# A change to a kernel

A Trainium2 kernel in raw Bass. Each change is traced through the code before it is run; then its result is given, and at the end why.

## The kernel

This version passes the check below. Parts that the changes do not touch are left out, as marked.

~~~python
from contextlib import ExitStack
import concourse.bass as bass
from concourse import mybir
F32 = mybir.dt.float32
F32R = mybir.dt.float32r
BF16 = mybir.dt.bfloat16
U8 = mybir.dt.uint8
U32 = mybir.dt.uint32
I32 = mybir.dt.int32
ALU = mybir.AluOpType
ACT = mybir.ActivationFunctionType
AX_X = mybir.AxisListType.X
P = 128
BIG = float(2 ** 100)
EPS = 1e-5
def xattn_moe_kernel(nc, x, ctx_in, masks_in, Wq, Wk, Wv, Wo, bq_bk, bv, bo,
                     router_w, router_b, expert_w, expert_b, out):
    B, T, D = x.shape
    S = ctx_in.shape[3]
    E = router_w.shape[1]
    H = 16
    DK = D // H
    SCALE = 1.0 / float(DK) ** 0.5
    KC = D // P
    TH = T // P
    G = 4
    NQ = H // G
    NP = TH * 2
    NF = 8
    NT = B * TH
    M0 = 8
    FB = (0, 5, B)
    NSP = [(FB[p + 1] - FB[p]) * TH for p in range(2)]
    NBP = [n + E - 1 for n in NSP]
    NB = sum(NBP)
    HR = 20
    CW = D + 4
    C_GATE, C_ID, C_MEAN, C_DEV = D, D + 1, D + 2, D + 3
    NS = max(NSP)
    CAPR = P + NS * P
    U0 = CAPR // P
    es = ExitStack()
    bias_d = nc.dram_tensor("expert_bias_parts", [2, E, D], F32).ap()
    rows_d = [nc.dram_tensor(f"rows_by_expert_{p}", [E * CAPR, CW], F32).ap() for p in range(2)]
    out_rows = out.rearrange("b t d -> (b t) d")
    with es:
        def sb(name, shape, dt=F32):
            return es.enter_context(nc.sbuf_tensor(name, shape, dt))
        def sem(name):
            return es.enter_context(nc.semaphore(name))
        identf = sb("identf", [P, P])
        identb = sb("identb", [P, P], BF16)
        idm = sb("idm", [P, S], BF16)
        sel = sb("sel", [P, M0, S], BF16)
        ind8 = sb("ind8", [P, 8])
        ind = sb("ind", [P, 2])
        iota8 = sb("iota8", [P, E])
        mhalf = sb("mhalf", [P, TH])
        w_nat = sb("w_nat", [P, 4, KC, D])
        ew = sb("ew", [P, KC, E, D])
        r_nat = sb("r_nat", [P, KC, E])
        bqk = sb("bqk", [P, 2, KC])
        bv_b = sb("bv_b", [P, D])
        bo_b = sb("bo_b", [P, D])
        rb_b = sb("rb_b", [P, E])
        eb = sb("eb", [E, D])
        am8 = sb("am8", [P, T + B], U8)
        amf = sb("amf", [P, T], BF16)
        kpf = sb("kpf", [P, B])
        xr = sb("xr", [P, NT, CW])
        ctxs = sb("ctxs", [P, B, KC, S])
        st1 = sb("st1", [P, TH, 6])
        mv1 = sb("mv1", [P, TH, 2])
        rs1 = sb("rs1", [P, TH])
        ve1 = sb("ve1", [P, TH])
        xn = sb("xn", [P, TH, D])
        xT = sb("xT", [P, KC, T])
        qH = sb("qH", [P, 3, KC, T], F32R)
        qL = sb("qL", [P, 3, KC, T], F32R)
        kH = sb("kH", [P, KC, S], F32R)
        kL = sb("kL", [P, 2, KC, S])
        kbH = sb("kbH", [P, 3, KC, 2, S], F32R)
        kbL = sb("kbL", [P, 3, KC, 2, S], F32R)
        va = sb("va", [S, 3, H, 2, DK])
        nm = sb("nm", [P, 2, TH, KC, M0], BF16)
        tT = sb("tT", [P, B, KC, T], BF16)
        mg = sb("mg", [P, TH])
        mr = sb("mr", [P, TH])
        nanf = sb("nanf", [P, 2, TH])
        pr = sb("pr", [S, 2 * NP // 2, KC, T])
        ou = sb("ou", [P, H // G, T])
        rd = sb("rd", [P, TH, H])
        on = sb("on", [P, TH, D])
        oT = sb("oT", [P, KC, T])
        st2 = sb("st2", [P, TH, 6])
        rs2 = sb("rs2", [P, NT])
        nb2 = sb("nb2", [P, NT])
        ve2 = sb("ve2", [P, TH])
        hT = sb("hT", [P, KC, T])
        utri = sb("utri", [P, P], BF16)
        onesb = sb("onesb", [P, P], BF16)
        bo3 = sb("bo3", [P, D], BF16)
        bor = sb("bor", [P, 2, D])
        tri8 = sb("tri8", [P, E, E])
        j128 = sb("j128", [P, E, NS])
        jblk = sb("jblk", [P, NBP[0]])
        jrow = sb("jrow", [P, NBP[0]])
        zer = sb("zer", [P, CW])
        oh = sb("oh", [P, NT, E], BF16)
        cum = sb("cum", [P, NT + 2, E], BF16)
        tot = sb("tot", [P, E])
        cmpn = sb("cmpn", [P, E, NS])
        nblk = sb("nblk", [P, E])
        trin = sb("trin", [P, E, E])
        endb = sb("endb", [P, E])
        first = sb("first", [P, E])
        rk = sb("rk", [P, TH, E])
        slot = sb("slot", [P, NT], U32)
        done = sb("done", [P, NBP[0], E + 1])
        mine = sb("mine", [P, NBP[0], E])
        place = sb("place", [P, NBP[0], E])
        bef = sb("bef", [P, NBP[0]])
        be = sb("be", [P, 2, 20], I32)
        ra = sb("ra", [P, 2, 20], I32)
        hb = sb("hb", [P, HR, CW])
        ob = sb("ob", [P, HR, D])
        ebs = sb("ebs", [E, 2, D], F32R)
        ebp = sb("ebp", [P, E, D], F32R)
        oner = sb("oner", [P, P], F32R)
        warm = sb("warm", [P, 512], BF16)
        bT = sb("bT", [P, 3, KC, P])
        lg = sb("lg", [P, TH, E])
        mx8 = sb("mx8", [P, TH, 8])
        ix8 = sb("ix8", [P, TH, 8], U32)
        ixf = sb("ixf", [P, TH])
        lc = sb("lc", [P, TH, E])
        le = sb("le", [P, TH, E])
        sm = sb("sm", [P, TH])
        ps = [es.enter_context(nc.psum_tensor(f"ps{i}", [P, 512], F32)) for i in range(8)]
        TR, PJ, OV = ps[0], ps[1], ps[7]
        SC = ps[2:6]
        RT = ps[6]
        RTk = RT[:, :].rearrange("p (k t) -> p k t", k=KC)
        TRk = TR[:, :].rearrange("p (k t) -> p k t", k=KC)
        PJk = PJ[:, :].rearrange("p (k t) -> p k t", k=KC)
        OVg = OV[:, :].rearrange("p (g t) -> p g t", g=2)
        def tile_row(r):
            return slice(32 * r, 32 * r + 32)
        NCONST = 12
        NLATE = 12
        S_ = {}
        def s(name):
            if name not in S_:
                S_[name] = sem(name)
            return S_[name]
        for n in ("d_w0 d_w1 d_w2 d_w3 d_e d_bqk d_mk d_bv d_bias d_z0 d_z1 d_c0 d_c1 d_sc0 d_sc1 d_ebs d_ebp "
                  "c_pool c_late c_ebp c_warm c_dve a_T a_mk a_kbH a_kbL "
                  "g_r1 g_r2 p_xT p_q p_k p_v p_st p_pv p_mx p_T p_ot p_on p_op p_hT p_lg "
                  "a_tT a_xT a_qH a_kH a_exp a_oT a_hT a_hn a_le "
                  "v_ve1 v_xn v_qL v_kL v_va v_mx v_on v_x1 v_ve2 v_nb v_lc v_oh "
                  "a_ov g_bo p_rk v_slot v_be a_eb v_eb p_bT a_bT a_ob p_by v_by "
                  "dve").split() + [f"d_x{b}" for b in range(B)] + [f"d_hb{i}" for i in range(HR)] + [f"d_o{i}" for i in range(HR)]:
            s(n)
        block = es.enter_context(nc.Block())
        ITER = range(-1, B)
        def phase(b):
            return int(b >= FB[1])
        def phase_of_block(j):
            return int(j >= NBP[0])
        def place_in_cum(t):
            return t + phase(t // TH)
        def hidden_bank(b):
            return PJk if B - 3 <= b < B - 1 else TRk
        TURN = [SC[0][:, 0:D], SC[1][:, 0:D]]
        PROD = [SC[2][:, 0:D], SC[3][:, 0:D], OV[:, 0:D]]
        def tiles(b):
            return slice(TH * b, TH * b + TH)
        @block.sync
        def _(sp):
            def load(b):
                sp.dma_start(xr[:, tiles(b), 0:D], x[b].rearrange("(h p) d -> p h d", p=P)).then_inc(s(f"d_x{b}"), 16)
            load(0)
            sp.dma_start(ctxs[:, 0, :, :], ctx_in[:, 0, :, :]).then_inc(s("d_c0"), 16)
            sp.dma_start(bqk[:, :, :], bq_bk).then_inc(s("d_bqk"), 16)
            sp.dma_start(am8[:, :], masks_in).then_inc(s("d_mk"), 16)
            load(1)
            sp.dma_start(bv_b[:, :], bv.partition_broadcast(P)).then_inc(s("d_bv"), 16)
            sp.dma_start(rb_b[:, :], router_b.partition_broadcast(P)).then_inc(s("d_bias"), 16)
            sp.dma_start(eb[:, :], expert_b).then_inc(s("d_bias"), 16)
            sp.dma_start(r_nat[:, :, :], router_w.rearrange("(k p) e -> p k e", p=P)).then_inc(s("d_bias"), 16)
            for n in range(3):
                sp.dma_start(bo_b[32 * n:32 * n + 1, :], bo.rearrange("(o d) -> o d", o=1)).then_inc(s("d_bias"), 16)
            sp.wait_ge(s("d_w2"), 16)
            for b in range(2, B):
                load(b)
            for k in range(KC):
                sp.dma_start(ew[:, k, :, :], expert_w.rearrange("e (k p) d -> k p e d", p=P)[k]).then_inc(s("d_e"), 16)
            sp.wait_ge(s("c_dve"), 3)
            zeros = zer[:, :].unsqueeze(1).to_broadcast([P, E, CW])
            sp.dma_start(rows_d[0].rearrange("(e r) d -> r e d", e=E)[0:P], zeros).then_inc(s("d_z0"), 16)
            sp.wait_ge(s("a_eb"), 1)
            sp.wait_ge(s("v_eb"), 1)
            sp.dma_start(bias_d.rearrange("n e d -> e n d"), ebs[:, :, :].bitcast(F32)).then_inc(s("d_ebs"), 16)
            sp.wait_ge(s("d_ebs"), 16)
            sp.wait_ge(s("c_ebp"), 2 + E // 2)
            for n in range(2):
                sp.dma_start(ebp[n:n + 1, :, :].bitcast(F32), bias_d[n:n + 1]).then_inc(s("d_ebp"), 16)
            sp.dma_start(rows_d[1].rearrange("(e r) d -> r e d", e=E)[0:P], zeros).then_inc(s("d_z1"), 16)
            rows = {}
            def load_addresses(p, n):
                some = range(n, min(n + 4, NBP[p]))
                _, values = nc.values_load_multi_w_load_instructions(
                    ra[0:1, p, some.start:some.stop], (mybir.EngineType.SP,), min_val=0, max_val=E * CAPR - P,
                    skip_runtime_bounds_check_because="a block starts at most CAPR - P rows into its expert's range")
                rows.update(zip(some, values))
            def load_block(j):
                p = phase_of_block(j)
                n = j - NBP[0] * p
                if n % 4 == 0 and n:
                    load_addresses(p, n)
                if j >= HR:
                    sp.wait_ge(s(f"d_o{j % HR}"), 16 * (j // HR))
                sp.dma_start(hb[:, j % HR, :], rows_d[p][bass.ds(rows[n], P), :]).then_inc(s(f"d_hb{j % HR}"), 16)
            for p in range(2):
                sp.wait_ge(s("v_be"), 2 * p + 1)
                load_addresses(p, 0)
                sp.wait_ge(s(f"d_z{p}"), 16)
                sp.wait_ge(s(f"d_sc{p}"), 16 * NSP[p])
                for j in range(NBP[p]):
                    load_block(NBP[0] * p + j)
            for i in range(HR):
                sp.wait_ge(s(f"d_o{i}"), 16 * len([j for j in range(NB) if j % HR == i]))
        @block.gpsimd
        def _(pool):
            c = s("c_pool")
            pool.memset(identf[:, :], 0.0).then_inc(c, 1)
            pool.memset(identb[:, :], 0.0).then_inc(c, 1)
            pool.memset(idm[:, :], 0.0).then_inc(c, 1)
            pool.memset(ind8[:, :], 1.0).then_inc(c, 1)
            pool.memset(mhalf[:, :], -0.5).then_inc(c, 1)
            pool.wait_ge(c, 5)
            for m in (identf, identb):
                pool.affine_select(out=m[:, :], in_=m[:, :], compare_op=ALU.not_equal, fill=1.0,
                                   base=0, pattern=[[-1, P]], channel_multiplier=1).then_inc(c, 1)
            pool.affine_select(out=idm[:, :], in_=idm[:, :], compare_op=ALU.not_equal, fill=1.0,
                               base=-M0, pattern=[[-1, S]], channel_multiplier=1).then_inc(c, 1)
            pool.affine_select(out=ind8[:, :], in_=ind8[:, :], compare_op=ALU.is_ge, fill=0.0,
                               base=0, pattern=[[-DK, 8]], channel_multiplier=1).then_inc(c, 1)
            pool.wait_ge(c, 9)
            pool.tensor_copy(sel[:, :, :], idm[:, :].unsqueeze(1).to_broadcast([P, M0, S])).then_inc(c, 1)
            pool.affine_select(out=ind8[:, :], in_=ind8[:, :], compare_op=ALU.is_ge, fill=0.0,
                               base=DK - 1, pattern=[[DK, 8]], channel_multiplier=-1).then_inc(c, 1)
            pool.wait_ge(c, 10)
            pool.affine_select(out=sel[:, :, :], in_=sel[:, :, :], compare_op=ALU.not_equal, fill=1.0,
                               base=0, pattern=[[-1, M0], [0, S]], channel_multiplier=1).then_inc(c, 1)
            def late_constants():
                n = s("c_late")
                pool.iota(iota8[:, :], pattern=[[1, E]], base=0, channel_multiplier=0,
                          allow_small_or_imprecise_dtypes=True).then_inc(n, 1)
                pool.memset(utri[:, :], 1.0).then_inc(n, 1)
                pool.memset(tri8[:, :, :], 1.0).then_inc(n, 1)
                pool.memset(onesb[:, :], 1.0).then_inc(n, 1)
                pool.iota(j128[:, :, :], pattern=[[CAPR, E], [P, NS]], base=P, channel_multiplier=0,
                          allow_small_or_imprecise_dtypes=True).then_inc(n, 1)
                pool.iota(jrow[:, :], pattern=[[P, NBP[0]]], base=0, channel_multiplier=0,
                          allow_small_or_imprecise_dtypes=True).then_inc(n, 1)
                pool.iota(jblk[:, :], pattern=[[1, NBP[0]]], base=0, channel_multiplier=0,
                          allow_small_or_imprecise_dtypes=True).then_inc(n, 1)
                for p in range(2):
                    pool.iota(cum[:, TH * FB[p] + p, :], pattern=[[U0, E]], base=1, channel_multiplier=0,
                              allow_small_or_imprecise_dtypes=True).then_inc(n, 1)
                pool.iota(xr[:, :, C_ID].bitcast(I32), pattern=[[P, NT]], base=0, channel_multiplier=1).then_inc(n, 1)
                pool.wait_ge(n, NLATE - 2)
                pool.affine_select(out=utri[:, :], in_=utri[:, :], compare_op=ALU.is_gt, fill=0.0,
                                   base=0, pattern=[[1, P]], channel_multiplier=-1).then_inc(n, 1)
                pool.affine_select(out=tri8[:, :, :], in_=tri8[:, :, :], compare_op=ALU.is_ge, fill=0.0,
                                   base=0, pattern=[[1, E], [-1, E]], channel_multiplier=0).then_inc(n, 1)
            def bias_operands():
                n = s("c_ebp")
                pool.memset(oner[:, :].bitcast(F32), 0.0).then_inc(n, 1)
                for e in range(0, E, 2):
                    pool.memset(ebp[:, e:e + 2, :].bitcast(F32), 0.0).then_inc(n, 1)
                pool.wait_ge(n, 1)
                pool.memset(oner[0:2, :].bitcast(F32), 1.0).then_inc(n, 1)
            def rsqrt1(b):
                pool.wait_ge(s("v_ve1"), b + 1)
                if b >= 1:
                    pool.wait_ge(s("v_xn"), b)
                pool.tensor_tensor(rs1[:, :], ve1[:, :], mhalf[:, :], ALU.pow).then_inc(s("g_r1"), 1)
            def output_bias():
                n = s("g_bo")
                pool.wait_ge(s("d_bias"), 16 * 6)
                pool.memset(bo3[:, :], 0.0).then_inc(n, 1)
                pool.wait_ge(n, 1)
                pool.tensor_copy(bo3[0:1, :], bo_b[0:1, :]).then_inc(n, 1)
                pool.tensor_copy(bo3[32:33, :], bo_b[32:33, :]).then_inc(n, 1)
                pool.tensor_copy(bo3[64:65, :], bo_b[64:65, :]).then_inc(n, 1)
                pool.wait_ge(n, 4)
                pool.tensor_tensor(bor[32:33, 0, :], bo_b[32:33, :], bo3[32:33, :], ALU.subtract).then_inc(n, 1)
                pool.tensor_tensor(bor[64:65, 0, :], bo_b[64:65, :], bo3[64:65, :], ALU.subtract).then_inc(n, 1)
                pool.wait_ge(n, 6)
                pool.tensor_copy(bo3[32:33, :], bor[32:33, 0, :]).then_inc(n, 1)
                pool.tensor_copy(bo3[64:65, :], bor[64:65, 0, :]).then_inc(n, 1)
                pool.wait_ge(n, 8)
                pool.tensor_tensor(bor[64:65, 1, :], bor[64:65, 0, :], bo3[64:65, :], ALU.subtract).then_inc(n, 1)
                pool.wait_ge(n, 9)
                pool.tensor_copy(bo3[64:65, :], bor[64:65, 1, :]).then_inc(n, 1)
                pool.wait_ge(n, 10)
            def rsqrt2(b):
                pool.wait_ge(s("v_ve2"), b + 1)
                pool.tensor_tensor(rs2[:, tiles(b)], ve2[:, :], mhalf[:, :], ALU.pow).then_inc(s("g_r2"), 1)
            def scatter(b):
                p = phase(b)
                if b == FB[p]:
                    pool.wait_ge(s(f"d_z{p}"), 16)
                    pool.wait_ge(s("c_late"), NLATE)
                pool.wait_ge(s("v_slot"), b + 1)
                for t in range(TH * b, TH * b + TH):
                    pool.indirect_dma_start(rows_d[p], bass.IndirectOffsetOnAxis(ap=slot[:, t:t + 1], axis=0),
                                            xr[:, t, :], None).then_inc(s(f"d_sc{p}"), 16)
            def store_block(j):
                pool.wait_ge(s("v_by"), j + 1)
                pool.indirect_dma_start(out_rows, bass.IndirectOffsetOnAxis(
                    ap=hb[:, j % HR, C_ID:C_ID + 1].bitcast(U32), axis=0), ob[:, j % HR, :], None,
                    bounds_check=B * T - 1, oob_is_err=False).then_inc(s(f"d_o{j % HR}"), 16)
            rsqrt1(0)
            rsqrt1(1)
            for i in ITER:
                A, C = i + 2, i - 1
                if i == -1:
                    late_constants()
                if 0 <= i - 3:
                    scatter(i - 3)
                if A + 1 < B:
                    rsqrt1(A + 1)
                if i == -1:
                    output_bias()
                if i == 1:
                    bias_operands()
                if 0 <= C < B:
                    rsqrt2(C)
            scatter(B - 3)
            store_block(0)
            rsqrt2(B - 1)
            for j in range(1, 4):
                store_block(j)
            scatter(B - 2)
            store_block(4)
            scatter(B - 1)
            for j in range(5, NB):
                store_block(j)
        RT_LG = RT[:, 256:256 + TH * E].rearrange("p (h e) -> p h e", h=TH)
        RT_RK = RT[:, 272:272 + TH * E].rearrange("p (h e) -> p h e", h=TH)
        RT_TOT = RT[:, 288:288 + E]
        RTb = RT[:, 0:KC * T // 2].bitcast(BF16).rearrange("p (c t) -> p c t", c=KC)
        @block.tensor
        def _(pe):
            def three(out_ap, l, r):
                n = 0
                for k in range(KC):
                    for a, c in ((l[0], r[0]), (l[0], r[1]), (l[1], r[0])):
                        n += 1
                        t = pe.matmul(out_ap, a(k), c(k), start=(n == 1), stop=(n == 3 * KC))
                return t
            def turn4(bank, src):
                for k in range(KC):
                    for h in range(TH):
                        t = pe.transpose(bank[:, k, h * P:(h + 1) * P], src(h, k), identf[:, :])
                return t
            def full(out_ap, l, r):
                for k in range(KC):
                    t = pe.matmul(out_ap, l(k), r(k), start=(k == 0), stop=(k == KC - 1))
                return t
            def a_keys(b):
                if b == 0:
                    pe.wait_ge(s("d_w1"), 16)
                pe.wait_ge(s("d_c1") if b else s("d_c0"), 16)
                for m in range(KC):
                    t = full(TR[:, m * S:(m + 1) * S], lambda k: w_nat[:, 1, k, m * P:(m + 1) * P],
                             lambda k: ctxs[:, b, k, :])
                t.then_inc(s("p_k"), 1)
            def a_values(b):
                if b == 0:
                    pe.wait_ge(s("d_w2"), 16)
                read("v_kL", b)
                full(TR[0:S, 0:D], lambda k: ctxs[:, b, k, :], lambda k: w_nat[:, 2, k, :]).then_inc(s("p_v"), 1)
            def a_x_turn(b):
                pe.wait_ge(s("v_xn"), b + 1)
                turn4(PJk, lambda h, k: xn[:, h, k * P:(k + 1) * P]).then_inc(s("p_xT"), 1)
            def a_queries(b):
                pe.wait_ge(s("a_xT"), b + 1)
                if b == 0:
                    pe.wait_ge(s("d_w0"), 16)
                for m in range(KC):
                    t = full(PJk[:, m, :], lambda k: w_nat[:, 0, k, m * P:(m + 1) * P], lambda k: xT[:, k, :])
                t.then_inc(s("p_q"), 1)
            def mx(b, h):
                if h == 0:
                    pe.wait_ge(s("a_kbH"), b + 1)
                    pe.wait_ge(s("a_tT"), b + 1)
                    pe.wait_ge(s("a_qH"), KC * (b + 1))
                for r in range(NP):
                    if b >= 1:
                        pe.wait_ge(s("a_exp"), 2 * NP * (b - 1) + NP * h + r + 1)
                    elif h == 1:
                        pe.wait_ge(s("v_mx"), r + 1)
                    pe.matmul(SC[r][:, 0:G * S], tT[:, b, 0, h * P:(h + 1) * P],
                              idm[:, :].unsqueeze(1).to_broadcast([P, G, S]), start=True, stop=False)
                for c in range(KC):
                    for r in range(NP):
                        t = pe.matmul(SC[r][:, c * 2 * S:(c + 1) * 2 * S], qH[tile_row(r), b % 3, c, h * P:(h + 1) * P],
                                      kbH[tile_row(r), b % 3, c, :, :], start=False, stop=(c == KC - 1))
                        if c == KC - 1:
                            t.then_inc(s("p_mx"), 1)
            def turn_max(b):
                pe.wait_ge(s("v_mx"), 2 * NP * (b + 1))
                for c in range(KC):
                    for h in range(TH):
                        t = pe.transpose(RTb[0:M0, c, h * P:(h + 1) * P], nm[:, b % 2, h, c, :], identb[:, :])
                t.then_inc(s("p_T"), 1)
            def st(b, e):
                if e == 0:
                    pe.wait_ge(s("a_T"), b + 1)
                    pe.wait_ge(s("a_kbL"), b + 1)
                    pe.wait_ge(s("v_qL"), b + 1)
                for r in range(NP):
                    if e == 1 and b + 1 < B:
                        pe.wait_ge(s("v_mx"), 2 * NP * (b + 1) + r + 1)
                    elif e == 1:
                        pe.wait_ge(s("a_exp"), 2 * NP * b + r + 1)
                    pe.matmul(SC[r][0:S, :], sel[:, 2 * r + e, :], tT[:, b, :, :], start=True, stop=False)
                for c in range(KC):
                    for n3, (kb, q) in enumerate(((kbH, qH), (kbL, qH), (kbH, qL))):
                        for r in range(NP):
                            t = pe.matmul(SC[r][0:S, c * T:(c + 1) * T], kb[tile_row(r), b % 3, c, e, :],
                                          q[tile_row(r), b % 3, c, :], start=False, stop=(c == KC - 1 and n3 == 2))
                            if c == KC - 1 and n3 == 2:
                                t.then_inc(s("p_st"), 1)
            def pv(b, g):
                pe.wait_ge(s("a_exp"), 2 * (NQ * b + g) + 2)
                pe.wait_ge(s("v_va"), b + 1)
                if g % 2 == 0 and NQ * b + g:
                    pe.wait_ge(s("a_ov"), 2 * b + g // 2)
                for j in range(G):
                    t = pe.matmul(OVg[32 * j:32 * j + 32, g % 2, :], va[:, b % 3, G * g + j, :, :],
                                  pr[:, 2 * (g % 2) + j // 2, j % 2, :], start=True, stop=True)
                t.then_inc(s("p_pv"), 1)
            def c_out_turn(b):
                pe.wait_ge(s("a_ov"), 2 * b + 2)
                for h, bank in ((1, PJ), (0, TR)):
                    if h == 0:
                        read("v_va", b + 3)
                    else:
                        read("v_x1", b - 1)
                        read("v_qL", b + 2)
                    for g in range(H // G):
                        t = pe.transpose(bank[:, g * P:(g + 1) * P], ou[:, g, h * P:(h + 1) * P], identf[:, :])
                    t.then_inc(s("p_ot"), 1)
            def c_norm_turn(b):
                pe.wait_ge(s("v_on"), TH * (b + 1))
                turn4(TRk, lambda h, k: on[:, h, k * P:(k + 1) * P]).then_inc(s("p_on"), 1)
            def c_project(b):
                pe.wait_ge(s("a_oT"), b + 1)
                if b == 0:
                    pe.wait_ge(s("d_w3"), 16)
                    pe.wait_ge(s("c_late"), NLATE)
                    pe.wait_ge(s("g_bo"), 10)
                for h in range(TH):
                    pe.matmul(PJk[:, h, :], onesb[:, :], bo3[:, :], start=True, stop=False)
                    for k in range(KC):
                        t = pe.matmul(PJk[:, h, :], oT[:, k, h * P:(h + 1) * P], w_nat[:, 3, k, :],
                                      start=False, stop=(k == KC - 1))
                t.then_inc(s("p_op"), 1)
            def c_hidden_turn(b):
                pe.wait_ge(s("a_hn"), b + 1)
                turn4(hidden_bank(b), lambda h, k: xr[:, TH * b + h, k * P:(k + 1) * P]).then_inc(s("p_hT"), 1)
            def c_logits(b):
                pe.wait_ge(s("a_hT"), b + 1)
                if b == 0:
                    pe.wait_ge(s("d_bias"), 16 * 6)
                if b >= 1:
                    pe.wait_ge(s("v_lc"), b)
                    pe.wait_ge(s("v_slot"), b)
                if b == FB[1]:
                    pe.wait_ge(s("v_be"), 2)
                for h in range(TH):
                    t = full(RT_LG[:, h, :], lambda k: hT[:, k, h * P:(h + 1) * P], lambda k: r_nat[:, k, :])
                t.then_inc(s("p_lg"), 1)
            def r_ranks(b):
                pe.wait_ge(s("v_oh"), b + 1)
                if b >= 1:
                    pe.wait_ge(s("v_slot"), b)
                for h in range(TH):
                    t = TH * b + h
                    pe.matmul(RT_RK[:, h, :], utri[:, :], oh[:, t, :], start=True, stop=False)
                    m = pe.matmul(RT_RK[:, h, :], onesb[:, :], cum[:, place_in_cum(t), :], start=False, stop=True)
                if b + 1 in FB:
                    m = pe.matmul(RT_TOT, onesb[:, :], cum[:, place_in_cum(t) + 1, :], start=True, stop=True)
                m.then_inc(s("p_rk"), 1)
# ... lines 500 to 537 left out
            def read(name, b, per=1):
                if 0 <= b < B:
                    pe.wait_ge(s(name), per * (b + 1))
            def keep_warm(n, bank=SC[3]):
                for _ in range(n):
                    pe.matmul(bank[:, :], warm[:, 0:P], warm[:, :], start=True, stop=True)
# ... lines 544 to 552 left out
            for i in ITER:
                A, M, C, R = i + 2, i + 1, i - 1, i - 2
# ... lines 555 to 652 left out
        def _(act):
            def block_copy(m):
                act.wait_ge(s("p_bT"), m + 1)
                if m >= 3:
                    act.wait_ge(s("p_by"), m - 2)
                act.activation(bT[:, m % 3, :, :], TURN[m % 2], ACT.Copy).then_inc(s("a_bT"), 1)
            def block_residual(m):
                if m >= HR:
                    act.wait_ge(s(f"d_o{m % HR}"), 16 * (m // HR))
                row = hb[:, m % HR, :]
                act.activation(ob[:, m % HR, :], row[:, 0:D], ACT.Identity, scale=row[:, C_DEV:C_DEV + 1],
                               bias=row[:, C_MEAN:C_MEAN + 1]).then_inc(s("a_ob"), 1)
            def block_step(j):
                if j < NB:
                    block_copy(j)
                if j >= 1:
                    block_residual(j - 1)
            def exp(b, e):
                for r in range(NP):
                    act.wait_ge(s("p_st"), 2 * NP * b + NP * e + r + 1)
                    if b or e:
                        act.wait_ge(s("p_pv"), NQ * b + 2 * e - 1 + r // 2)
                    act.activation(pr[:, r, :, :], SC[r][0:S, :], ACT.Exp, scale=SCALE).then_inc(s("a_exp"), 1)
            def out_copy(b, half):
                act.wait_ge(s("p_pv"), 4 * b + 2 * half + 2)
                if b >= 1:
                    act.wait_ge(s("p_ot"), TH * b)
                act.activation(ou[:, 2 * half:2 * half + 2, :], OVg, ACT.Copy).then_inc(s("a_ov"), 1)
            def keys_high(b):
                act.wait_ge(s("p_k"), b + 1)
                if b >= 1:
                    act.wait_ge(s("v_kL"), b)
                    act.wait_ge(s("a_kbH"), b)
                for m in range(KC):
                    act.activation(kH[:, m, :], TR[:, m * S:(m + 1) * S], ACT.Identity,
                                   bias=bqk[:, 1, m:m + 1]).then_inc(s("a_kH"), 1)
            def x_high(b):
                act.wait_ge(s("p_xT"), b + 1)
                if b >= 1:
                    act.wait_ge(s("p_q"), b)
                act.activation(xT[:, :, :], PJ[:, :], ACT.Copy).then_inc(s("a_xT"), 1)
            def queries_high(b):
                act.wait_ge(s("p_q"), b + 1)
                for m in range(KC):
                    act.activation(qH[:, b % 3, m, :], PJk[:, m, :], ACT.Identity,
                                   bias=bqk[:, 0, m:m + 1]).then_inc(s("a_qH"), 1)
            def gate_exp(b):
                act.wait_ge(s("v_lc"), b + 1)
                act.activation(le[:, :, :], lc[:, :, :], ACT.Exp).then_inc(s("a_le"), 1)
            def norm_high(b):
                act.wait_ge(s("p_on"), b + 1)
                if b >= 1:
                    act.wait_ge(s("p_op"), b)
                act.activation(oT[:, :, :], TR[:, :], ACT.Copy).then_inc(s("a_oT"), 1)
            def hidden_high(b):
                act.wait_ge(s("p_hT"), b + 1)
                if b >= 1:
                    act.wait_ge(s("p_lg"), b)
                act.activation(hT[:, :, :], hidden_bank(b), ACT.Copy).then_inc(s("a_hT"), 1)
            def max_copy(b):
                act.wait_ge(s("p_T"), b + 1)
                act.activation(tT[0:M0, b, :, :], RTb[0:M0], ACT.Copy).then_inc(s("a_T"), 1)
            def hidden(b):
                act.wait_ge(s("v_nb"), b + 1)
                for h in range(TH):
                    t = TH * b + h
                    a = act.activation(xr[:, t, 0:D], xr[:, t, 0:D], ACT.Identity, scale=rs2[:, t:t + 1],
                                       bias=nb2[:, t:t + 1])
                a.then_inc(s("a_hn"), 1)
            def masks():
                act.wait_ge(s("d_mk"), 16)
                act.activation(amf[:, :], am8[:, 0:T], ACT.Copy, scale=-BIG).then_inc(s("a_mk"), 1)
                act.activation(kpf[:, :], am8[:, T:T + B], ACT.Copy, scale=-BIG).then_inc(s("a_mk"), 1)
                act.wait_ge(s("a_mk"), 2)
                mask_table(0)
            def mask_table(b):
                act.activation(tT[:, b, :, :], amf[:, :].unsqueeze(1).to_broadcast([P, KC, T]), ACT.Identity,
                               bias=kpf[:, b:b + 1]).then_inc(s("a_tT"), 1)
            def keys_masked_high(b):
                act.wait_ge(s("a_kH"), KC * (b + 1))
                if b >= 3:
                    act.wait_ge(s("p_st"), 2 * NQ * (b - 2))
                if b == 0:
                    act.wait_ge(s("c_dve"), 5)
                for e in range(2):
                    a = act.activation(kbH[:, b % 3, :, e, :], kH[:, :, :].bitcast(F32), ACT.Copy, scale=ind[:, e:e + 1])
                a.then_inc(s("a_kbH"), 1)
            def keys_masked_low(b):
                act.wait_ge(s("v_kL"), b + 1)
                for e in range(2):
                    a = act.activation(kbL[:, b % 3, :, e, :], kL[:, b % 2, :, :], ACT.Copy, scale=ind[:, e:e + 1])
                a.then_inc(s("a_kbL"), 1)
            def split_expert_bias():
                act.wait_ge(s("d_bias"), 16 * 6)
                act.activation(ebs[:, 0, :], eb[:, :], ACT.Copy).then_inc(s("a_eb"), 1)
# ... lines 748 to 763 left out
            for i in ITER:
                A, M, C, R = i + 2, i + 1, i - 1, i - 2
# ... lines 766 to 834 left out
        def _(v):
            cnt = [0]
            def link(ins):
                cnt[0] += 1
                ins.then_inc(s("dve"), 1)
                v.wait_ge(s("dve"), cnt[0])
# ... lines 841 to 846 left out
            def ln_stats(b, stt, mvt, vet, name):
                for h in range(TH):
                    i = v.bn_stats(stt[:, h, :], xr[:, TH * b + h, 0:D])
                link(i)
                for h in range(TH):
                    i = v.bn_aggr(mvt[:, h, :], stt[:, h, :])
                link(i)
                v.tensor_scalar(vet[:, :], mvt[:, :, 1], EPS, None, ALU.add).then_inc(s(name), 1)
            def ln1_stats(b):
                v.wait_ge(s(f"d_x{b}"), 16)
                if b >= 1:
                    v.wait_ge(s("g_r1"), b)
                    v.wait_ge(s("v_xn"), b)
                ln_stats(b, st1, mv1, ve1, "v_ve1")
            def ln1_apply(b):
                v.wait_ge(s("g_r1"), b + 1)
                if b >= 1:
                    v.wait_ge(s("p_xT"), b)
                for h in range(TH):
                    i = v.tensor_scalar(xn[:, h, :], xr[:, TH * b + h, 0:D], mv1[:, h, 0:1], rs1[:, h:h + 1],
                                        ALU.subtract, ALU.mult)
                i.then_inc(s("v_xn"), 1)
            def keys_low(bn):
                v.wait_ge(s("a_kH"), KC * (bn + 1))
                if bn >= 2:
                    v.wait_ge(s("a_kbL"), bn - 1)
                for m in range(KC):
                    i = v.scalar_tensor_tensor(out=kL[:, bn % 2, m, :], in0=TR[:, m * S:(m + 1) * S],
                                               scalar=bqk[:, 1, m:m + 1], in1=kH[:, m, :].bitcast(F32),
                                               op0=ALU.add, op1=ALU.subtract)
                i.then_inc(s("v_kL"), 1)
            def values(bn):
                v.wait_ge(s("p_v"), bn + 1)
                if bn >= 3:
                    v.wait_ge(s("p_pv"), NQ * (bn - 2))
                v.tensor_tensor(va[:, bn % 3, :, 0, :], TR[0:S, 0:D].rearrange("p (h d) -> p h d", h=H),
                                bv_b[0:S, :].rearrange("p (h d) -> p h d", h=H), ALU.add).then_inc(s("v_va"), 1)
            def empty_rows(b):
                v.wait_ge(s("v_mx"), 2 * NP * (b + 1))
                link(v.tensor_scalar(mg[:, :], nm[:, b % 2, :, 0, 0], BIG / 2, None, ALU.is_lt))
                link(v.reciprocal(mr[:, :], mg[:, :]))
                link(v.tensor_tensor(nanf[:, b % 2, :], mg[:, :], mr[:, :], ALU.mult))
            def queries_low(bn):
                pn = bn % 3
                v.wait_ge(s("a_qH"), KC * (bn + 1))
                if bn >= 3:
                    v.wait_ge(s("p_st"), 2 * NQ * (bn - 2))
                for m in range(KC):
                    i = v.scalar_tensor_tensor(out=qL[:, pn, m, :], in0=PJk[:, m, :], scalar=bqk[:, 0, m:m + 1],
                                               in1=qH[:, pn, m, :].bitcast(F32), op0=ALU.add, op1=ALU.subtract)
                i.then_inc(s("v_qL"), 1)
# ... lines 898 to 910 left out
            def route_choice(b):
# ... lines 912 to 922 left out
                link(v.tensor_reduce(sm[:, :], le[:, :, :], AX_X, ALU.add))
                v.reciprocal(xr[:, tiles(b), C_GATE], sm[:, :])
            def slots(b):
                v.wait_ge(s("p_rk"), b + 1)
                link(v.tensor_tensor(rk[:, :, :], RT_RK, oh[:, tiles(b), :], ALU.mult))
                v.tensor_reduce(slot[:, tiles(b)], rk[:, :, :], AX_X, ALU.max).then_inc(s("v_slot"), 1)
            def block_counts(p):
                if p == 0:
                    v.wait_ge(s("a_T"), B)
                link(v.tensor_copy(tot[:, :], RT_TOT))
                link(v.tensor_tensor(cmpn[:, :, :], tot[:, :].unsqueeze(2).to_broadcast([P, E, NS]), j128[:, :, :], ALU.is_gt))
                link(v.tensor_reduce(nblk[:, :], cmpn[:, :, :], AX_X, ALU.add))
                link(v.tensor_tensor(trin[:, :, :], tri8[:, :, :], nblk[:, :].unsqueeze(1).to_broadcast([P, E, E]), ALU.mult))
                link(v.tensor_reduce(endb[:, :], trin[:, :, :], AX_X, ALU.add))
            def block_rows(p):
                n = NBP[p]
                dn, mn, pl = done[:, 0:n, :], mine[:, 0:n, :], place[:, 0:n, :]
                v.scalar_tensor_tensor(out=first[:, :], in0=endb[:, :], scalar=-float(P), in1=tot[:, :],
                                       op0=ALU.mult, op1=ALU.add)
                link(v.tensor_tensor(dn[:, :, 1:E + 1], endb[:, :].unsqueeze(1).to_broadcast([P, n, E]),
                                     jblk[:, 0:n].unsqueeze(2).to_broadcast([P, n, E]), ALU.is_le))
                v.tensor_tensor(mn, dn[:, :, 0:E], dn[:, :, 1:E + 1], ALU.subtract)
                link(v.tensor_tensor(pl, first[:, :].unsqueeze(1).to_broadcast([P, n, E]),
                                     jrow[:, 0:n].unsqueeze(2).to_broadcast([P, n, E]), ALU.add))
                link(v.tensor_tensor(pl, pl, mn, ALU.mult))
                v.tensor_reduce(ra[:, p, 0:n], pl, AX_X, ALU.max).then_inc(s("v_be"), 1)
            def block_experts(p):
                n = NBP[p]
                link(v.tensor_reduce(bef[:, 0:n], done[:, 0:n, 1:E + 1], AX_X, ALU.add))
                v.tensor_scalar(be[:, p, 0:n], bef[:, 0:n], float(E - 1), None, ALU.min).then_inc(s("v_be"), 1)
            def maxima(b, h):
                if h == 0 and b >= 2:
                    v.wait_ge(s("p_T"), b - 1)
                for r in range(NP):
                    v.wait_ge(s("p_mx"), 2 * NP * b + NP * h + r + 1)
                    v.tensor_reduce(nm[:, b % 2, h, :, 2 * r:2 * r + 2],
                                    SC[r][:, 0:G * S].rearrange("p (c e s) -> p c e s", c=KC, e=2),
                                    AX_X, ALU.max, negate=True).then_inc(s("v_mx"), 1)
            def normalise(b):
                if b >= 1:
                    v.wait_ge(s("p_on"), b)
                o4 = [bank[:, :].rearrange("p (n z d) -> p n z d", n=H, z=2) for bank in (TR, PJ)]
                for n, h in enumerate((1, 0)):
                    v.wait_ge(s("p_ot"), TH * b + n + 1)
                    link(v.reciprocal(rd[:, h, :], o4[h][:, :, 1, 0]))
                    v.scalar_tensor_tensor(out=on[:, h, :].rearrange("p (n d) -> p n d", n=H), in0=o4[h][:, :, 0, :],
                                           scalar=nanf[:, b % 2, h:h + 1],
                                           in1=rd[:, h, :].unsqueeze(2).to_broadcast([P, H, DK]),
                                           op0=ALU.mult, op1=ALU.mult).then_inc(s("v_on"), 1)
            def residual(b):
                v.wait_ge(s("p_op"), b + 1)
                v.tensor_tensor(xr[:, tiles(b), 0:D], xr[:, tiles(b), 0:D], PJk, ALU.add).then_inc(s("v_x1"), 1)
                v.wait_ge(s("v_x1"), b + 1)
                if b >= 1:
                    v.wait_ge(s("v_nb"), b)
                ln_stats(b, st2, xr[:, tiles(b), C_MEAN:C_MEAN + 2], ve2, "v_ve2")
            def hidden_offset(b):
                v.wait_ge(s("g_r2"), b + 1)
                v.tensor_tensor(xr[:, tiles(b), C_DEV], ve2[:, :], rs2[:, tiles(b)], ALU.mult)
                v.scalar_tensor_tensor(out=nb2[:, tiles(b)], in0=xr[:, tiles(b), C_MEAN], scalar=-1.0, in1=rs2[:, tiles(b)],
                                       op0=ALU.mult, op1=ALU.mult).then_inc(s("v_nb"), 1)
            def block_out(m):
                v.wait_ge(s("p_by"), m + 1)
                v.wait_ge(s("a_ob"), m + 1)
                v.scalar_tensor_tensor(out=ob[:, m % HR, :], in0=PROD[m % 3], scalar=hb[:, m % HR, C_GATE:C_GATE + 1],
                                       in1=ob[:, m % HR, :], op0=ALU.mult, op1=ALU.add).then_inc(s("v_by"), 1)
            def block_step(j):
                if j >= 2:
                    block_out(j - 2)
# ... lines 992 to 1002 left out
            for i in ITER:
                A, M, C, R = i + 2, i + 1, i - 1, i - 2
                isA, isM, isS, isC, isR = (0 <= n < B for n in (A, M, i, C, R))
                for f in range(NF):
# ... lines 1007 to 1032 left out
                    if f == 5:
                        if isR and i < B - 1:
                            if R == 0:
                                v.wait_ge(s("c_late"), NLATE)
                            route_logits(R)
                        if A + 1 < B:
# ... lines 1039 to 1089 left out
_OUTS = [((8, 256, 256), 'float32')]
def _tiles(a):
    return a.reshape(a.shape[0] // P, P, -1).transpose(1, 0, 2)
def _layouts(np, inputs):
    i = {n.replace("L0_xattn_", "").replace("L0_ffn_", ""): np.asarray(a) for n, a in inputs.items()}
    D, H = i["Wq"].shape[0], 16
    DK = D // H
# ... lines 1097 to 1099 left out
    B, S = ctx.shape[1:]
# ... lines 1101 to 1110 left out
def kernel(**inputs):
# ... lines 1112 to 1117 left out
    for name, a in _layouts(_np, inputs).items():
        a = _np.ascontiguousarray(a)
        arrays[f"in_{name}_dram"] = a
        args.append(nc.dram_tensor(f"in_{name}_dram", a.shape, _mybir.dt.from_np(a.dtype), kind="ExternalInput").ap())
    for i, (shape, dtype) in enumerate(_OUTS):
        dt = _mybir.dt.from_np(_np.dtype(dtype))
        args.append(nc.dram_tensor(f"out_{i}_dram", shape, dt, kind="ExternalOutput").ap())
# ... lines 1125 to 1128 left out
~~~

## The check

Each version is built for the chip and then run in the instruction-level simulator with its race detector on. The run must end, and the outputs must be finite and agree with the reference within bounds. A version can fail by a data race, a semaphore race, a deadlock, NaN or inf, wrong values, a read of memory that it has not written, or a refusal by the build. The simulator fills memory that was never written with NaN and refuses most reads of bytes that still belong to an earlier tile.

## Change 1, to the kernel above

~~~diff
--- before.py
+++ after.py
@@ -34,7 +34,7 @@
     NBP = [n + E - 1 for n in NSP]
     NB = sum(NBP)
     HR = 20
-    CW = D + 4
+    CW = D + 16
     C_GATE, C_ID, C_MEAN, C_DEV = D, D + 1, D + 2, D + 3
     NS = max(NSP)
     CAPR = P + NS * P
~~~

### Trace

1. The diff has one hunk. `CW` goes from D + 4 to D + 16. With D = 256 (`_OUTS` shape (8, 256, 256)), that is 260 to 272 fp32 columns, 1040 to 1088 bytes a row. It touches `xr` [P, NT, CW], `hb` [P, HR, CW], `zer` [P, CW], the DRAM tensors `rows_d` [E * CAPR, CW], the two zero-fill DMAs, the DMA in `load_block` and the indirect DMA in `scatter`. `C_GATE, C_ID, C_MEAN, C_DEV` stay 256, 257, 258, 259. No semaphore, count or PSUM bank changes.

2. Sizes: B = 8, T = 256, TH = 2, NT = 16, HR = 20. `xr` grows by 16 × 48 = 768 bytes a partition, `hb` by 20 × 48 = 960, `zer` by 48, in all 1776 bytes. S is not printed, so the total cannot be formed, and the growth is small. Row starts stay multiples of 4 bytes, which meets the element alignment that the Trainium skill, "SBUF — State Buffer", asks of fp32 operands.

3. Who writes the columns of `xr`?
- 0:256: `sp.dma_start(xr[:, tiles(b), 0:D], ...)`, then `residual` and `hidden`.
- 256: `v.reciprocal(xr[:, tiles(b), C_GATE], sm[:, :])`.
- 257: `pool.iota(xr[:, :, C_ID].bitcast(I32), ...)`.
- 258:260: `bn_aggr` into `xr[:, tiles(b), C_MEAN:C_MEAN + 2]`, with 259 rewritten by `hidden_offset`.
At CW = 260 these cover the row exactly. At CW = 272 columns 260 to 271 have no printed writer. The VectorE set-up lines and parts of `route_choice`, `route_logits` and `block_step` are left out, and the diff adds nothing there.

4. Who reads those columns? `scatter` passes `xr[:, t, :]` as source, the whole row of 272. First call: i = 3, `scatter(0)`, p = 0, after `d_z0` ≥ 16, `c_late` ≥ 12, `v_slot` ≥ 1; t = 0, 1. A middle call, `scatter(4)` at i = 7, waits `v_slot` ≥ 5, t = 8, 9. The last, `scatter(B - 1)`, p = 1, t = 14, 15. Every one of the 16 DMAs takes 48 bytes a partition that no printed line has written. The first such read is `xr[:, 0, 260:272]`, and it happens on every schedule.

5. What becomes of those bytes? Memory never written holds NaN in the simulator. The scatter is a plain copy, so NaN lands in columns 260:272 of the chosen rows of `rows_d[p]`. The stated refusal concerns bytes that still belong to an earlier tile; `xr` is allocated once in `es` and no earlier tensor was released before it. The check, however, lists "a read of memory that it has not written" as a failure, and this source range fits that wording directly.

6. Does the NaN reach arithmetic? `load_block` copies `rows_d[p][bass.ds(rows[n], P), :]` into `hb[:, j % HR, :]`, all 272 columns. The printed readers of `hb` take `row[:, 0:D]`, `C_DEV:C_DEV + 1`, `C_MEAN:C_MEAN + 1`, `C_GATE:C_GATE + 1` and `C_ID:C_ID + 1`. None goes past 259. The TensorE block turn is left out; its targets `TURN` are D wide. The store sends `ob[:, j % HR, :]`, D wide. So the outputs stay finite and unchanged as far as printed lines show.

7. The zero fill: `zer[:, :].unsqueeze(1).to_broadcast([P, E, CW])` goes to rows 0:P of each expert's range, after `c_dve` ≥ 3. Source and destination both follow `CW`, so the shapes agree. The writer of `zer` is among the lines left out, so its width is not established here.

8. Is a DRAM read of unwritten rows new? `first = tot - P * endb` and `jrow` make an expert's last block end at `tot`, so a short block reaches back into the zeroed first P rows. Row indices count rows, not bytes: CAPR = 128 + 10 × 128 = 1408, `max_val = E * CAPR - P`, neither depends on `CW`. Addresses and bounds are as before.

9. Ordering: the new columns have no engine writer, so they add no unordered pair in `xr`. In `hb` they travel with the same DMA under `d_hb{j % HR}`, and reuse at j = 20 still waits `d_o0` ≥ 16. The first and last blocks, j = 0 and j = NB − 1, see the same counts.

10. Weighing: build, semaphores, races and values close in steps 2, 6, 8 and 9. One fault stays open and is certain on every schedule: `scatter(0)` reads `xr[:, 0, 260:272]`, for which no writer is printed. NaN carried through `rows_d` and `hb` comes later and never meets compute. Whether a DMA source read of unwritten SBUF is refused, the Trainium skill does not say; the check's own wording counts it. The forecast is a failure by a read of never-written memory at the first scatter, with a pass as the main alternative.

Verdict before the run: it reads memory that it has not written, or goes out of bounds (chance of passing: 30 in 100).

### Result

The version read memory that it had not written, or went out of bounds.

~~~text
RuntimeError: Attempt to read data for sbuf tensor xr (id: 25) accessed memory that's partially uninitialized
~~~

## Trying a fix

Step 4 found this fault: tensor `xr` in the message is the source `xr[:, t, :]` of `scatter`, and "partially uninitialized" fits columns 260 to 271. The repair must write them before `scatter(0)`; `late_constants` already fills `C_ID`, and `scatter` waits for its count.

~~~diff
--- before.py
+++ after.py
@@ -148,5 +148,5 @@
             return slice(32 * r, 32 * r + 32)
         NCONST = 12
-        NLATE = 12
+        NLATE = 13
         S_ = {}
         def s(name):
@@ -271,4 +271,5 @@
                               allow_small_or_imprecise_dtypes=True).then_inc(n, 1)
                 pool.iota(xr[:, :, C_ID].bitcast(I32), pattern=[[P, NT]], base=0, channel_multiplier=1).then_inc(n, 1)
+                pool.memset(xr[:, :, C_DEV + 1:CW], 0.0).then_inc(n, 1)
                 pool.wait_ge(n, NLATE - 2)
                 pool.affine_select(out=utri[:, :], in_=utri[:, :], compare_op=ALU.is_gt, fill=0.0,
~~~

The memset covers columns 260 to 271 of all 16 tiles. The first ten increments become eleven, the two `affine_select` calls bring `c_late` to 13, and every printed wait uses `NLATE`, so `scatter(0)` follows the write. The columns overlap no printed writer. The risks are a literal count in a left-out line, or a left-out fill of `zer` that is narrower than `CW`. Both look unlikely. Chance of passing: 90 in 100.

The patched version passed the check.

The run confirms the cause and the whole patch. The pass also bears out the forecast's two guesses at left-out lines: no literal `c_late` count broke, and the fill of `zer` was wide enough for the check. The patch cures the fault: the padding is written, and `scatter` waits for it. It gives up no part of the change, at the price of one more Pool instruction; the patched version was not run on a chip.

## Why change 1 failed

The rule comes from the message: a DMA source range in SBUF that is only partly written is refused, whatever is done with the bytes later. Before the change the same line was safe because `CW = D + 4` ended the row at `C_DEV`, the last written column. On a chip (not run) the stale columns would pass through `rows_d` into `hb`, where no printed compute reads past column 259, so by the printed code only the checker objects.

The trace in hindsight. Step 4 decided it, built on the column list of step 3. One sentence of step 5 did not hold in the run: NaN does not land in columns 260:272 of `rows_d`, because the read of `xr` is refused first. The result settles the doubt of steps 5 and 10: an unwritten DMA source range in SBUF is refused at the read, so the NaN path of step 6 is never reached. The sentence of step 10 that has NaN carried through `rows_d` and `hb` later did not hold either, for the same reason. It also bears out step 3, which rested on left-out VectorE lines holding no writer for columns 260 to 271. Step 7 left the writer of `zer` open; the patched version leaves `zer` untouched at the same `CW` and passes, so that fill is no fault. Step 6 rested on the left-out TensorE block turn.

To carry over. When a row width such as `CW` grows, list the written columns against every read, a DMA's source included, that takes the whole row with `:`. Padding columns need a writer ordered before that read, or must be left out of its range. Where the added write increments a semaphore that the read waits on, the awaited total must grow with it if the wait is still to cover every increment.
